# A change to a kernel

A Trainium2 kernel in raw Bass. Each change is traced through the code before it is run; then its result is given, and at the end why.

## The inputs

From the reference program:

~~~python
kernel_name = 'mk_flamingo_gated_d2_seqx_r4_02cdb5'
~~~

The reference program's inputs, by name, type and shape:

~~~text
x: float32 [16, 256, 256]
ctx_1024: float32 [16, 256, 256]
mask_B_ik0: int32 [16]
g_xattn: float32 [2]
g_ffn: float32 [2]
L0_xattn_Wq: float32 [256, 256]
L0_xattn_Wk: float32 [256, 256]
L0_xattn_Wv: float32 [256, 256]
L0_xattn_bv: float32 [256]
L0_xattn_Wo: float32 [256, 256]
L0_xattn_bo: float32 [256]
L0_ffn_gate_w: float32 [8, 256]
L0_ffn_up_w: float32 [8, 256, 256]
L0_ffn_up_b: float32 [8, 256]
L0_ffn_down_w: float32 [8, 256, 256]
L0_ffn_down_b: float32 [8, 256]
L0_ffn_sh_up_w: float32 [256, 256]
L0_ffn_sh_up_b: float32 [256]
L0_ffn_sh_down_w: float32 [256, 256]
L0_ffn_sh_down_b: float32 [256]
L1_xattn_W_q: float32 [256, 256]
L1_xattn_W_k: float32 [256, 256]
L1_xattn_W_v: float32 [256, 256]
L1_xattn_W_o: float32 [256, 256]
L1_ffn_Wp: float32 [256, 256]
L1_ffn_sim_matrix: float32 [8, 256]
L1_ffn_temperature: float32 []
L1_ffn_W1: float32 [8, 256, 1024]
L1_ffn_b1: float32 [8, 1024]
L1_ffn_W2: float32 [8, 1024, 256]
L1_ffn_b2: float32 [8, 256]
~~~

## The kernel

This version passes the check below. Parts that the changes do not touch are left out, as marked.

~~~python
from contextlib import ExitStack, nullcontext
import concourse.bass as bass
from concourse import mybir
P = 128
F32 = mybir.dt.float32
F32R = mybir.dt.float32r
BF16 = mybir.dt.bfloat16
I32 = mybir.dt.int32
U32 = mybir.dt.uint32
ALU = mybir.AluOpType
ACT = mybir.ActivationFunctionType
AX_X = mybir.AxisListType.X
# ... lines 13 to 15 left out
class Step:
    def __init__(self, pair, off, count):
        self.pair, self.off, self.count = pair, off, count
    def at(self, d):
        return self.pair * 2 + (self.off + d)
    def half(self, d):
        return self.pair + (self.off + d) // 2
    def par(self, d):
        return (self.off + d) % 2
    def has(self, d):
        return not isinstance(self.pair, int) or 0 <= self.at(d) < self.count
# ... lines 27 to 41 left out
def need(eng, sem, value, base=0):
    if isinstance(value, int) and value <= 0:
        return
    eng.wait_ge(sem, value + base)
# ... lines 46 to 50 left out
class Resident:
    def __init__(self, nc, ctx, tokens, width):
        def sb(name, shape, dt):
            return ctx.enter_context(nc.sbuf_tensor(name, shape, dt))
# ... lines 55 to 57 left out
        self.rows_sent = [[ctx.enter_context(nc.semaphore(f"rows_sent{layer}{n}")) for n in range(2)] for layer in range(2)]
# ... lines 59 to 61 left out
def clear_semaphores(nc, ctx_sems):
    with nc.Block() as block:
        @block.gpsimd
        def _(pool):
            for s in ctx_sems:
                pool.sem_clear(s)
def setup_phase(nc, keep, g_xattn, g_ffn):
    with ExitStack() as ctx:
# ... lines 70 to 74 left out
        def _(sp):
            for n, g in enumerate((g_xattn, g_ffn)):
                row = g.rearrange("(a n) -> a n", a=1)
                sp.dma_start(gates[:, 2 * n:2 * n + 2], row.to_broadcast((P, 2))).then_inc(gates_loaded, 16)
        @block.scalar
        def _(act):
# ... lines 81 to 83 left out
        def _(pool):
# ... lines 85 to 91 left out
TS = 256
# ... lines 93 to 102 left out
class Routed:
    def __init__(self, nc, ctx, layer, tokens, D, F):
        tag = f"t{layer}_"
        def sb(name, shape, dt=F32):
            return ctx.enter_context(nc.sbuf_tensor(tag + name, shape, dt))
# ... lines 108 to 115 left out
class ExpertWeights:
    def __init__(self, nc, ctx, layer, D, F):
        tag = f"t{layer}_"
        def sb(name, shape, dt=F32):
            return ctx.enter_context(nc.sbuf_tensor(tag + name, shape, dt))
        def sem(name):
            s = ctx.enter_context(nc.semaphore(tag + name))
            self.all_sems.append(s)
            return s
# ... lines 125 to 133 left out
    def load_first(self, eng, up_w, down_w, down_b):
# ... lines 135 to 137 left out
        eng.dma_start(self.down_bias[:], row.to_broadcast((P,) + tuple(down_b.shape))).then_inc(self.bias_loaded, 16)
def layer_phase(nc, keep, routed, layer, x_in, ctx_in, lens, weights, biases, F, up_b, gate, shared, load_experts, xs, x_acc):
    B, S, D = ctx_in.shape
    H, HD = 16, D // 16
    KC, TC = D // P, S // P
    causal = soft = layer == 0
    scale = HD ** -0.5
    PAIRS = ((0, 0), (1, 0), (2, 0), (0, 1), (1, 1), (0, 2))
    STACK = HD * len(PAIRS)
# ... lines 147 to 152 stand in the diff
    NP = 2 * GH
    PAD = VW - HD
    gate_col = layer
# ... lines 156 to 158 left out
    R = region_rows(tokens)
# ... lines 160 to 162 left out
    GW = E if soft else D + E
    J = tokens // TS
    all_sems = []
    with ExitStack() as ctx:
        def sb(name, shape, dt=F32):
            return ctx.enter_context(nc.sbuf_tensor(f"a{layer}_" + name, shape, dt))
        def pair(name, shape, dt=F32):
            return [sb(f"{name}{n}", shape, dt) for n in range(2)]
        def rsb(name, shape, dt=F32):
            return ctx.enter_context(nc.sbuf_tensor(f"r{layer}_" + name, shape, dt))
        def sem(name):
            s = ctx.enter_context(nc.semaphore(f"a{layer}_" + name))
            all_sems.append(s)
            return s
        def sems(name):
            return [sem(f"{name}{n}") for n in range(2)]
        def rsem(name):
            s = ctx.enter_context(nc.semaphore(f"r{layer}_" + name))
# ... lines 181 to 184 left out
        assert HH * HD == P
        ctx_rows = pair("ctx_rows", [P, TC, D])
        xn = pair("xn", [P, TC, D])
        xn_t = [pair(f"xn_t{n}_", [P, KC, S], F32R) for n in range(2)]
        ctx_t = [pair(f"ctx_t{n}_", [P, KC, S], F32R) for n in range(2)]
# ... lines 190 to 195 left out
        qk = sb("qk", [P, 2 * KC, S])
        rest = sb("rest", [P, 2 * KC, S])
        parts = pair("parts", [P, 2 * KC, 3, S], BF16)
        q_stack = pair("q_stack", [P, H, S], BF16)
        k_stack = pair("k_stack", [P, H, S], BF16)
# ... lines 201 to 209 stand in the diff
        den_recip = sb("den_recip", [P, KC, S])
        heads_t = pair("heads_t", [P, KC, S])
        if causal:
            mask_st = sb("mask_st", [P, 2, P], BF16)
            mask_ts = sb("mask_ts", [P, 2, P], BF16)
            bv_rows = sb("bv_rows", [P, KC, GH, 2, HD])
            bv_cols = sb("bv_cols", [P, KC, P])
            bo_rows = sb("bo_rows", [P, D])
        else:
            lens_i = sb("lens_i", [P, B], I32)
            lens_f = sb("lens_f", [P, B])
            iota_t = sb("iota_t", [P, S])
            neg_col = sb("neg_col", [P, 1])
            valid = sb("valid", [P, S])
            mask_row = pair("mask_row", [P, S], BF16)
# ... lines 225 to 297 left out
        stage = [ctx.enter_context(nc.psum_tensor(f"a{layer}_stage{n}", [P, 512], F32)) for n in range(2)]
# ... lines 299 to 310 left out
        bo_gated = sem("bo_gated")
# ... lines 312 to 332 left out
        k_done = sem("k_done")
        v_done = sem("v_done")
        q_ready = sem("q_ready")
        k_ready = sem("k_ready")
        v_ready = sem("v_ready")
        valid_done = sem("valid_done")
# ... lines 339 to 341 left out
        parts_ready = sem("parts_ready")
        stacked = [sems(f"stacked_half{n}_") for n in range(2)]
# ... lines 344 to 351 stand in the diff
        max_stacked = [sems(f"max_stacked_half{half}_") for half in range(2)]
        scores_t_done = sem("scores_t_done")
        probs_ready = sem("probs_ready")
        pv_done = sem("pv_done")
# ... lines 356 to 394 left out
        rows_sent = keep.rows_sent[layer]
        table_step = rsem("table_step")
        x_stored = rsem("x_stored")
        if soft:
# ... lines 399 to 407 left out
        N_CONSTS = 2 if causal else 1
        N_READY = 8
# ... lines 410 to 415 stand in the diff
        def stage_view(n):
            return stage[n % 2][:].rearrange("p (c h d) -> p c d h", c=KC * KC, d=HD) if n < 2 else stage[n % 2][:]
        def x_rows(b):
            at = b * TC
            return keep.x[:, at:at + TC, :] if isinstance(b, int) else keep.x[:, bass.ds(at, TC), :]
        block = ctx.enter_context(nc.Block())
        @block.sync
        def _(sp):
# ... lines 424 to 428 left out
            if causal:
                bv, bo = biases
                sp.dma_start(ctx_rows[1][:, 0], bv.rearrange("(a d) -> a d", a=1).to_broadcast((P, D))).then_inc(consts_loaded, 16)
                sp.dma_start(bo_rows[:], bo.rearrange("(a d) -> a d", a=1).to_broadcast((P, D))).then_inc(consts_loaded, 16)
            else:
                sp.dma_start(lens_i[:], lens.rearrange("(a n) -> a n", a=1).to_broadcast((P, B))).then_inc(consts_loaded, 16)
            sp.dma_start(up_b_rows[:], up_b.rearrange("e (c p) -> (e c) p", p=P)).then_inc(r_loaded, 16)
            if soft:
# ... lines 437 to 441 left out
                sp.dma_start(sh_down_bias[:], sh_down_b.rearrange("(a d) -> a d", a=1).to_broadcast((P, D))).then_inc(r_loaded, 16)
            else:
# ... lines 444 to 446 left out
                sp.dma_start(temp[:], temperature.rearrange("(a d) -> a d", a=1).to_broadcast((P, 1))).then_inc(r_loaded, 16)
            sp.wait_ge(consts_ready, N_READY)
            if causal:
                sp.wait_ge(bv_spread, 1)
            def store_x(i):
                b = i.at(-2) if soft else i.at(-1)
                sp.wait_ge(sh_added if soft else x_updated, b + 1)
                sp.dma_start(acc_tiles[b], x_rows(b)).then_inc(x_stored, 16)
            def step(i):
                if i.has(5):
                    need(sp, stats_done, i.at(3) + 1)
                    sp.dma_start(x_rows(i.at(5)), x_tiles[i.at(5)]).then_inc(x_loaded[i.par(5)], 16)
                if i.has(4):
                    need(sp, ctx_turned, i.at(2) + 1)
                    sp.dma_start(ctx_rows[i.par(4)][:], ctx_tiles[i.at(4)]).then_inc(ctx_loaded[i.par(4)], 16)
                if i.has(2):
                    p = i.par(2)
                    need(sp, parts_ready, i.at(2) + 1)
                    for half in range(2):
                        need(sp, scores_t_done, i.at(0) * H + HH * (half + 1))
                        hs = slice(half * HH, half * HH + HH)
                        at = 0
                        for q, k in PAIRS:
                            sp.dma_start(q_stack[p][at:at + HD, hs, :], parts[p][:, half, q, :]).then_inc(stacked[half][p], 16)
# ... lines 471 to 476 stand in the diff
                    store_x(i)
            pipeline(sp, step, B, FIRST, LAST, HEAD, TAIL)
# ... lines 479 to 486 left out
        def _(pool):
            for n in range(2):
                nc.gpsimd.memset(q_stack[n][STACK:P, :, :], 1.0).then_inc(ones_filled, 1)
# ... lines 490 to 492 left out
            if causal:
# ... lines 494 to 504 left out
            else:
                nc.gpsimd.iota(iota_t[:], pattern=[[1, S]], base=0, channel_multiplier=0,
                               allow_small_or_imprecise_dtypes=True).then_inc(consts_step, 1)
                nc.gpsimd.memset(neg_col[:], NEG_LO).then_inc(consts_step, 1)
                pool.wait_ge(consts_step, 3)
                nc.gpsimd.memset(neg_col[STACK:STACK + 1, :], NEG_HI).then_inc(consts_step, 1)
                pool.wait_ge(consts_step, 4)
            nc.gpsimd.memset(var_eps[:], 1.0).then_inc(consts_ready, 1)
            def rstd_of(b):
# ... lines 514 to 517 left out
                if causal:
                    pool.wait_ge(xn_ready, b + 1)
                    if isinstance(b, int) and b == 0:
                        pool.wait_ge(bo_gated, 1)
                    nc.gpsimd.tensor_tensor(x_rows(b), x_rows(b), bo_rows[:].unsqueeze(1).to_broadcast((P, TC, D)), ALU.add).then_inc(x_biased, 1)
# ... lines 523 to 537 left out
            nc.gpsimd.affine_select(out=before16[:], in_=before16[:], compare_op=ALU.is_gt, fill=0.0, base=0,
                                    pattern=[[1, P]], channel_multiplier=-1).then_inc(r_consts_step, 1)
            nc.gpsimd.iota(pad_rows[:, :, D + 1], pattern=[[P, TT]], base=tokens, channel_multiplier=1,
# ... lines 541 to 546 stand in the diff
                pool.wait_ge(sim_step, 2)
                nc.gpsimd.tensor_tensor(sim_rnorm[:], sim_ss_min[:], minus_half[0:E, 0:1], ALU.pow).then_inc(sim_step, 1)
            def route_rstd(i):
# ... lines 550 to 558 left out
            def bias_x(i):
                b = i.at(-1)
                pool.wait_ge(r_xn_ready, b + 1)
# ... lines 562 to 567 stand in the diff
                pool.wait_ge(rows_copied, b + 1)
                for k in range(2):
                    for c in range(TC):
                        pool.indirect_dma_start(out=xs, out_offset=bass.IndirectOffsetOnAxis(ap=slot[p][:, k, c:c + 1], axis=0),
                                                in_=rows[p][:, k, c, :], in_offset=None).then_inc(rows_sent[p], 16)
            def step(i):
                if i.has(2):
                    b, p = i.at(2), i.par(2)
                    pool.wait_ge(part_hi, b + 1)
                    nc.gpsimd.tensor_tensor(rest[:], qk[:], parts[p][:, :, 0, :], ALU.subtract).then_inc(part_rest, 1)
                if not soft and i.has(-2):
                    invert_norm(i)
                if i.has(2):
                    b, p = i.at(2), i.par(2)
                    pool.wait_ge(part_mid, b + 1)
                    nc.gpsimd.tensor_tensor(parts[p][:, :, 2, :], rest[:], parts[p][:, :, 1, :], ALU.subtract).then_inc(parts_ready, 1)
                if i.has(-1):
                    route_rstd(i)
                    if soft:
# ... lines 587 to 592 stand in the diff
            for n in range(2):
                pool.wait_ge(rows_sent[n], 16 * 2 * TC * B // 2)
        @block.vector
        def _(dve):
            for n in range(2):
                nc.vector.memset(v_pad[n][:], 0.0).then_inc(consts_ready, 1)
                nc.vector.memset(k_stack[n][STACK:P, :, :], 1.0).then_inc(consts_ready, 1)
            for at, value in ((0, 0.0), (PAD, 1.0), (PAD + HD, 0.0)):
                nc.vector.memset(ones_pad[:, at:at + HD], value).then_inc(consts_ready, 1)
            dve.wait_ge(consts_ready, N_READY)
            dve.wait_ge(consts_loaded, 16 * N_CONSTS)
            if causal:
                for m in range(KC):
                    src = ctx_rows[1][:, 0, m * P:(m + 1) * P].rearrange("p (half n d) -> p half n d", half=2, d=HD)
                    for half in range(2):
                        last = nc.vector.tensor_copy(bv_rows[:, m, :, half, :], src[:, half])
                last.then_inc(bv_spread, 1)
            else:
                nc.vector.tensor_copy(lens_f[:], lens_i[:]).then_inc(bo_gated, 1)
                dve.wait_ge(bo_gated, 1)
# ... lines 613 to 629 left out
            for c in range(KC):
                for m in range(KC):
                    src = w_rows[:, 3, c, m * P:(m + 1) * P].rearrange("p (half n d) -> p half n d", half=2, d=HD)
# ... lines 633 to 635 left out
            for n in range(3):
                dve.wait_ge(w_hi_done, n + 1)
                nc.vector.tensor_tensor(w_view(w_t[1], n), stage_view(n), w_view(w_t[0], n).bitcast(F32), ALU.subtract).then_inc(w_ready, 1)
# ... lines 639 to 642 left out
            if causal:
# ... lines 644 to 646 left out
                nc.vector.tensor_scalar(bo_rows[:], bo_rows[:], keep.tanh_gates[:, gate_col:gate_col + 1], None, ALU.mult).then_inc(bo_gated, 1)
            dve.wait_ge(r_consts_ready, 1)
            dve.wait_ge(r_loaded, 16 * N_LOADS)
            if soft:
                nc.vector.tensor_scalar(sh_down[:], sh_down[:], 0.5, None, ALU.mult)
                nc.vector.tensor_scalar(sh_down_bias[:], sh_down_bias[:], keep.tanh_gates[:, ffn_gate_col:ffn_gate_col + 1], None,
                                        ALU.mult).then_inc(prep_done, 1)
            else:
                dve.wait_ge(sim_step, 3)
                nc.vector.tensor_scalar(sim_unit[:], sim_rows[:], sim_rnorm[:, 0:1], None, ALU.mult).then_inc(sim_step, 1)
                nc.vector.reciprocal(temp_recip[:], temp[:]).then_inc(prep_done, 1)
                dve.wait_ge(prep_done, 1)
# ... lines 659 to 675 stand in the diff
                dve.wait_ge(pv_done, b * GROUPS + (m + 1) * 2)
                nc.vector.reciprocal(den_recip[:, m, cols], pv[m][:, S + part * P:S + part * P + P]).then_inc(recip_done, 1)
            def divide(i, d, m):
                b, p = i.at(d), i.par(d)
                need(dve, o_done, b - 1)
                dve.wait_ge(recip_done, (b * KC + m + 1) * TC)
                nc.vector.tensor_tensor(heads_t[p][:, m, :], pv[m][:, 0:S], den_recip[:, m, :], ALU.mult).then_inc(heads_t_ready, 1)
            def update_x(i):
                b = i.at(-1)
                dve.wait_ge(o_done, b + 1)
                if causal:
                    dve.wait_ge(x_biased, b + 1)
# ... lines 688 to 700 stand in the diff
                nc.vector.tensor_tensor(lo, bank[:], hi.bitcast(F32), ALU.subtract).then_inc(ready, 1)
            def row_maxima(i, h):
                dve.wait_ge(scores_done, i.at(1) * H + h + 1)
                bank = scores[h % 2]
                if causal:
                    nc.vector.reduce_max(row_max[:, 0, h:h + 1], bank[:, 0:P], AX_X)
                    nc.vector.reduce_max(row_max[:, 1, h:h + 1], bank[:, P:3 * P], AX_X).then_inc(maxed, 1)
                else:
                    nc.vector.reduce_max(row_max[:, :, h], bank[:].rearrange("p (c t) -> p c t", c=TC), AX_X).then_inc(maxed, 1)
            def split_max(i, half):
                b = i.at(1)
                n = 2 * b + half + 1
                hs = slice(half * HH, half * HH + HH)
                dve.wait_ge(maxed, b * H + HH * (half + 1))
# ... lines 715 to 727 stand in the diff
                for c in range(TC):
                    last = nc.vector.bn_stats(r_stats[:, c, :], keep.x[:, b * TC + c, :])
                last.then_inc(r_stats_done, 1)
# ... lines 731 to 735 left out
            def route_apply(i):
                b, p = i.at(-1), i.par(-1)
                dve.wait_ge(r_rstd_done, b + 1)
                need(dve, rows_sent[p], i.half(-1) * 16 * 2 * TC)
                for c in range(TC):
                    last = nc.vector.tensor_scalar(rows[p][:, 0, c, 0:D], keep.x[:, b * TC + c, :], r_mean_var[:, c, 0:1],
                                                   r_rstd[:, c:c + 1], ALU.subtract, ALU.mult)
# ... lines 743 to 752 left out
            def pick_top(i):
                wait_apart(dve, gate_copied if soft else scores_ready, i.at(-2) + 1, consts_ready, 1)
# ... lines 755 to 757 left out
            def pick_index(i):
# ... lines 759 to 763 left out
                nc.vector.tensor_tensor(below_top[:], top[:], top[:, :, 0:1].to_broadcast((P, TC, E)), ALU.subtract).then_inc(below_done, 1)
# ... lines 765 to 776 left out
            def sum_shares(i):
# ... lines 778 to 780 left out
                if soft:
# ... lines 782 to 785 left out
                    nc.vector.tensor_tensor(share[:], exps[:, :, 0:2], exp_recip[:].unsqueeze(2).to_broadcast((P, TC, 2)), ALU.mult).then_inc(share_step, 1)
                else:
                    nc.vector.tensor_tensor(share_sum[:], exps[:, :, 0], exps[:, :, 1], ALU.add).then_inc(share_step, 1)
            def weigh_rows(i):
# ... lines 790 to 802 left out
                nc.vector.tensor_copy(rows[p][:, :, :, D + 1], token_ids[:, bass.ds(b * TC, TC)].unsqueeze(1).to_broadcast((P, 2, TC))).then_inc(rows_ready, 1)
            def place_rows(i):
# ... lines 805 to 807 left out
                nc.vector.tensor_tensor(place[:], stage[1][:, 0:TC * E].rearrange("p (c e) -> p c e", c=TC),
                                        next_row[:].unsqueeze(1).to_broadcast((P, TC, E)), ALU.add).then_inc(placed, 1)
                dve.wait_ge(placed, b + 1)
                nc.vector.tensor_tensor(next_row[:], next_row[:], stage[1][:, TC * E:TC * E + E], ALU.add).then_inc(counted, 1)
                nc.vector.tensor_tensor(place_of[:].rearrange("p k c e -> p k (c e)"), one_hot[:].rearrange("p k c e -> p k (c e)"),
                                        place[:].rearrange("p c e -> p (c e)").unsqueeze(1).to_broadcast((P, 2, TC * E)), ALU.mult).then_inc(place_picked, 1)
# ... lines 814 to 819 left out
            def bend_hidden(i):
# ... lines 821 to 823 left out
                nc.vector.scalar_tensor_tensor(out=flat[0], in0=flat[1], scalar=1.0, in1=flat[0],
                                               op0=ALU.add, op1=ALU.mult).then_inc(sh_hidden_ready, 1)
            def add_shared(i):
# ... lines 827 to 830 left out
                nc.vector.scalar_tensor_tensor(out=at, in0=stage[1][:], scalar=keep.tanh_gates[:, ffn_gate_col:ffn_gate_col + 1],
                                               in1=at, op0=ALU.mult, op1=ALU.add).then_inc(sh_added, 1)
            def step(i):
# ... lines 834 to 837 left out
                if not causal and i.has(2):
                    evac_k(i)
                for h in range(H):
                    if h == 12 and i.has(4):
# ... lines 842 to 872 stand in the diff
                    if h == 10 and i.has(-1):
# ... lines 874 to 882 stand in the diff
                    if h == 12 and soft and i.has(-2):
                        bend_hidden(i)
# ... lines 885 to 888 left out
                    if h == 14 and i.has(4):
                        ln_apply(i.at(4), i.par(4))
# ... lines 891 to 900 stand in the diff
                steps[0] += 1
                ins.then_inc(table_step, 1)
                dve.wait_ge(table_step, steps[0])
            dve.wait_ge(counted, B)
            tail_step(nc.vector.tensor_tensor(pad_slot_f[:], next_row[:].unsqueeze(2).to_broadcast((P, E, TT)),
                                              pad_offset[:].unsqueeze(1).to_broadcast((P, E, TT)), ALU.add))
            nc.vector.tensor_copy(pad_slot[:], pad_slot_f[:])
            tail_step(nc.vector.tensor_tensor(count[:], next_row[:], region_start[:], ALU.subtract))
            tail_step(nc.vector.tensor_tensor(beyond[:], count[:].unsqueeze(2).to_broadcast((P, E, J)),
                                              full_steps[:].unsqueeze(1).to_broadcast((P, E, J)), ALU.is_gt))
# ... lines 911 to 915 left out
            tail_step(nc.vector.tensor_tensor(past[:], tile_iota[:].unsqueeze(2).to_broadcast((P, tiles, E)),
                                              ends[:].unsqueeze(1).to_broadcast((P, tiles, E)), ALU.is_ge))
            tail_step(nc.vector.reduce_sum(region[:], past[:], AX_X))
            tail_step(nc.vector.tensor_tensor(past_tiles[:], past[:], n_tiles[:].unsqueeze(1).to_broadcast((P, tiles, E)), ALU.mult))
            tail_step(nc.vector.reduce_sum(first_tile[:], past_tiles[:], AX_X))
            tail_step(nc.vector.tensor_tensor(in_region[:], tile_iota[:], first_tile[:], ALU.subtract))
            tail_step(nc.vector.tensor_scalar(row_f[:], region[:], float(R), None, ALU.mult))
# ... lines 923 to 933 left out
        def _(act):
            for n in range(3):
                act.wait_ge(w_turned, n + 1)
                nc.scalar.activation(w_view(w_t[0], n), stage_view(n), ACT.Copy).then_inc(w_hi_done, 1)
            act.wait_ge(w_turned, 4)
            nc.scalar.activation(wo_t[:].rearrange("p m d -> p (m d)"), stage[1][:], ACT.Copy).then_inc(wo_ready, 1)
# ... lines 940 to 942 left out
            if causal:
                act.wait_ge(bv_turned, 1)
                nc.scalar.activation(bv_cols[:].rearrange("p m c -> p (m c)"), stage[0][:, 0:KC * P], ACT.Copy).then_inc(bv_copied, 1)
            act.wait_ge(prep_turned, 1)
            nc.scalar.activation(routed.up_bias[:], stage[0][:, 0:E * FC], ACT.Copy).then_inc(prep_copied, 1)
            act.wait_ge(prep_turned, 2)
            if soft:
                nc.scalar.activation(gate_w[:], stage[1][:, 0:KC * E].rearrange("p (k e) -> p k e", k=KC), ACT.Copy).then_inc(prep_copied, 1)
                act.wait_ge(prep_turned, 3)
                nc.scalar.activation(sh_up_bias[:], stage[0][:, 0:KC], ACT.Copy)
                nc.scalar.activation(sh_half_bias[:], stage[0][:, 0:KC], ACT.Copy, scale=0.5).then_inc(prep_copied, 1)
                act.wait_ge(prep_copied, 3)
            else:
                nc.scalar.activation(gate_w[:, :, 0:D], stage[1][:].rearrange("p (k d) -> p k d", k=KC), ACT.Copy).then_inc(prep_copied, 1)
                act.wait_ge(prep_turned, 3)
                nc.scalar.activation(sim_t[:], stage[0][:, 0:KC * E].rearrange("p (k e) -> p k e", k=KC), ACT.Copy).then_inc(prep_copied, 1)
                act.wait_ge(prep_turned, 4)
                nc.scalar.activation(gate_w[:, :, D:D + E], stage[1][:, 0:KC * E].rearrange("p (k e) -> p k e", k=KC), ACT.Copy).then_inc(prep_copied, 1)
            def evac_q(i):
# ... lines 962 to 964 left out
                nc.scalar.activation(qk[:, 0:KC, :].rearrange("p c s -> p (c s)"), stage[0][:], ACT.Copy, scale=scale).then_inc(q_ready, 1)
            def evac_k(i):
                b = i.at(2)
                act.wait_ge(k_done, b + 1)
                nc.scalar.activation(qk[:, KC:2 * KC, :].rearrange("p c s -> p (c s)"), stage[0][:], ACT.Copy).then_inc(k_ready, 1)
            def evac_v(i):
                b, p = i.at(1), i.par(1)
                act.wait_ge(v_done, b + 1)
                need(act, pv_done, (b - 1) * GROUPS)
                nc.scalar.activation(v_pad[p][:, PAD:].rearrange("p (n w) -> p n w", w=VW)[:, :, 0:HD],
                                     stage[1][:].rearrange("p (n w) -> p n w", w=HD), ACT.Copy).then_inc(v_ready, 1)
            def cut_hi(i):
                b, p = i.at(2), i.par(2)
                act.wait_ge(q_ready, b + 1)
                act.wait_ge(k_ready, b + 1)
                for half in range(2):
                    need(act, stacked[half][p], i.half(2) * 16 * STACK_DMAS)
                nc.scalar.activation(parts[p][:, :, 0, :], qk[:], ACT.Copy).then_inc(part_hi, 1)
            def cut_mid(i):
                act.wait_ge(part_rest, i.at(2) + 1)
                nc.scalar.activation(parts[i.par(2)][:, :, 1, :], rest[:], ACT.Copy).then_inc(part_mid, 1)
# ... lines 986 to 998 stand in the diff
                need(act, q_done, b - 1)
                nc.scalar.activation(xn_t[p][0][:].rearrange("p c s -> p (c s)"), stage[0][:], ACT.Copy).then_inc(xn_hi_done, 1)
            def evac_ctx(i):
                b, p = i.at(3), i.par(3)
                act.wait_ge(ctx_turned, b + 1)
                need(act, v_done, b - 1)
                nc.scalar.activation(ctx_t[p][0][:].rearrange("p c s -> p (c s)"), stage[1][:], ACT.Copy).then_inc(ctx_hi_done, 1)
            def exponentials(i, h):
                b = i.at(0)
                width = 3 * P if causal else 4 * P
                act.wait_ge(scores_t_done, b * H + h + 1)
                if h % GH == 0:
                    need(act, pv_done, b * GROUPS + h // GH - 1)
                nc.scalar.activation(probs[h % NP][:, 0:width], scores_t[h % 2][:, 0:width], ACT.Exp).then_inc(probs_ready, 1)
            def evac_gate(i):
                b = i.at(-2)
                act.wait_ge(gate_done, b + 1)
                if soft:
                    need(act, index_done, b)
                    nc.scalar.activation(raw_scores[:], stage[1][:, 0:TC * E].rearrange("p (c e) -> p c e", c=TC), ACT.Copy).then_inc(gate_copied, 1)
                else:
# ... lines 1020 to 1023 left out
                    for c in range(TC):
                        last = nc.scalar.activation(raw_scores[:, c, :], stage[c][:, D:D + E], ACT.Copy)
# ... lines 1026 to 1039 left out
            def evac_route(i):
                b = i.at(-1)
                act.wait_ge(r_xn_turned, b + 1)
# ... lines 1043 to 1051 stand in the diff
                    evac_q(i)
                if i.has(0):
                    stack_max(i, 0, 1)
                if causal and i.has(2):
                    evac_k(i)
# ... lines 1057 to 1081 stand in the diff
            pipeline(act, step, B, FIRST, LAST, HEAD, TAIL)
        @block.tensor
        def _(pe):
# ... lines 1085 to 1102 left out
            if causal:
# ... lines 1104 to 1110 left out
            if soft:
# ... lines 1112 to 1120 left out
                pe.wait_ge(bo_gated, 1)
# ... lines 1122 to 1140 left out
            def turn(bank, src, done):
                for kc in range(KC):
                    for c in range(TC):
                        last = nc.tensor.transpose(bank[:, kc * S + c * P:kc * S + c * P + P], src(c, kc), keep.ident[:])
# ... lines 1145 to 1153 left out
            def project(bank, n, cols, done):
                for c in range(TC):
                    for kc in range(KC):
                        for w, x in TERMS:
                            last = nc.tensor.matmul(bank[:, c * D:(c + 1) * D], cols[x][:, kc, c * P:(c + 1) * P], w_t[w][:, n, kc, :],
                                                    start=(kc == 0 and (w, x) == TERMS[0]), stop=(kc == KC - 1 and (w, x) == TERMS[-1]))
# ... lines 1160 to 1166 stand in the diff
            def project_q(i):
                b, p = i.at(2), i.par(2)
                pe.wait_ge(xn_t_ready, b + 1)
                need(pe, max_t_ready, 2 * i.at(0) + 1)
                need(pe, r_xn_t_ready, i.upto(-2))
                project_t(stage[0], 0, xn_t[p], q_done)
            def turn_max_late(i):
                need(pe, ctx_t_ready, i.upto(2))
                if soft:
# ... lines 1176 to 1178 left out
                need(pe, v_ready, i.upto(0))
                need(pe, x_updated, i.at(-1))
                turn_max(i, 0, 1)
            def project_k(i):
                b, p = i.at(2), i.par(2)
                pe.wait_ge(ctx_t_ready, b + 1)
                pe.wait_ge(q_ready, b + 1)
                project_t(stage[0], 1, ctx_t[p], k_done)
# ... lines 1187 to 1266 left out
            def score_head(i, h):
                b, p = i.at(1), i.par(1)
                if h % HH == 0:
                    pe.wait_ge(stacked[h // HH][p], (i.half(1) + 1) * 16 * STACK_DMAS)
                need(pe, maxed, b * H + h - 1)
                bank, q, k = scores[h % 2], q_stack[p], k_stack[p]
                at = slice(0, STACK + MASK_ROWS)
                if causal:
# ... lines 1275 to 1280 left out
                    for c in range(TC):
                        last = nc.tensor.matmul(bank[:, c * S:(c + 1) * S], q[at, h, c * P:(c + 1) * P], k[at, h, :], start=True, stop=True)
                last.then_inc(scores_done, 1)
# ... lines 1284 to 1293 stand in the diff
                    nc.tensor.matmul(bank[:, P:2 * P], k[at, h, 0:P], q[at, h, P:S], start=True, stop=True)
                    nc.tensor.matmul(bank[:, 2 * P:3 * P], keep.ident16[:], mask_ts[:, 1, :], start=True, stop=False)
                    last = nc.tensor.matmul(bank[:, 2 * P:3 * P], k[at, h, P:S], q[at, h, P:S], start=False, stop=True)
# ... lines 1297 to 1300 left out
            def mix_group(i, d, g):
                b, p = i.at(d), i.par(d)
                pe.wait_ge(probs_ready, b * H + (g + 1) * GH)
                if g == 0:
                    pe.wait_ge(v_ready, b + 1)
# ... lines 1306 to 1308 left out
                own = PAD * (1 - half)
                for what in range(2):
                    for t in range(TC):
                        first, col = (t * P, t * S) if causal else (0, t * S)
                        for n in range(GH):
                            h = g * GH + n
                            at = own + (t * H + h) * VW
                            cols = v_pad[p][:, at:at + VW] if what == 0 else ones_pad[:, own:own + VW]
                            last = nc.tensor.matmul(bank[n * VW:(n + 1) * VW, what * S + first:what * S + S], cols,
                                                    probs[h % NP][:, col:col + S - first], start=(half == 0 and what == 0 and t == 0),
                                                    stop=(half == 1 and what == 1 and t == TC - 1), tile_position=(0, n * VW))
                last.then_inc(pv_done, 1)
            def step(i):
                if i.has(2):
                    project_q(i)
                if i.has(-1):
                    mix_group(i, -1, GROUPS - 1)
# ... lines 1326 to 1329 left out
                for h in range(H):
                    if i.has(1):
                        score_head(i, h)
                    if i.has(0):
# ... lines 1334 to 1352 stand in the diff
                    if h == 13 and i.has(-1):
                        turn_route(i)
                    if h == 15 and soft and i.has(-2):
# ... lines 1356 to 1358 left out
def expert_phase(nc, keep, routed, held, layer, F, act_func, up_w, down_w, down_b, xs, x_acc):
# ... lines 1360 to 1362 left out
    KC, FC = D // P, F // P
    tiles = tile_count(tokens)
    tag = f"e{layer}_"
# ... lines 1366 to 1369 left out
    with ExitStack() as ctx:
        def sb(name, shape, dt=F32):
            return ctx.enter_context(nc.sbuf_tensor(tag + name, shape, dt))
        def sem(name):
            s = ctx.enter_context(nc.semaphore(tag + name))
            all_sems.append(s)
            return s
# ... lines 1377 to 1390 left out
        def bank(name):
            return ctx.enter_context(nc.psum_tensor(tag + name, [P, 512], F32))
        turned = bank("turned")
# ... lines 1394 to 1434 left out
        def cut_weights_lo(eng, ops, e, n):
            eng.wait_ge(w_hi_done, e + 1)
            ops.tensor_tensor(up_lo[n][:], up[n][:], up_hi[n][:].bitcast(F32), ALU.subtract).then_inc(w_cut[n], 1)
            ops.tensor_tensor(down_lo[n][:], down[n][:], down_hi[n][:].bitcast(F32), ALU.subtract).then_inc(w_cut[n], 1)
# ... lines 1439 to 1443 left out
        def _(sp):
            def load_rows(t, n):
# ... lines 1446 to 1451 left out
                sp.dma_start(xs_rows[n][:], xs[bass.ds(row, TS), :].rearrange("(c p) w -> p c w", p=P)).then_inc(xs_loaded[n], 16)
# ... lines 1453 to 1470 left out
        def _(pool):
# ... lines 1472 to 1496 left out
        def _(dve):
            def turn_out(t, n):
                dve.wait_ge(xs_turned, t + 1)
                src = turned[:, 0:KC * TS]
                if split:
                    hi, lo = (parts[n][:].rearrange("p k s -> p (k s)") for parts in (xs_hi, xs_lo))
                    nc.vector.tensor_copy(hi, src).then_inc(xs_hi_done, 1)
                    dve.wait_ge(xs_hi_done, t + 1)
                    nc.vector.tensor_tensor(lo, src, hi.bitcast(F32), ALU.subtract).then_inc(xs_t_ready, 1)
                else:
                    nc.vector.tensor_copy(xs_t[n][:].rearrange("p k s -> p (k s)"), src).then_inc(xs_t_ready, 1)
            def cut_hidden(t):
                for g in range(N_BANKS):
                    hi, lo = (x[:, g * PER_BANK:(g + 1) * PER_BANK, :].rearrange("p k s -> p (k s)") for x in (hidden_hi, hidden_lo))
                    dve.wait_ge(hidden_hi_done, N_BANKS * t + g + 1)
                    nc.vector.tensor_tensor(lo, h_bank[g][:], hi.bitcast(F32), ALU.subtract).then_inc(hidden_cut, 1)
# ... lines 1513 to 1519 left out
            def step(i):
# ... lines 1521 to 1531 left out
                nc.vector.tensor_tensor(y_biased[p][:], y_bank[:].rearrange("p (c d) -> p c d", c=TT),
                                        down_bias[:, bass.ds(e, 1), :].to_broadcast((P, TT, D)), ALU.add).then_inc(bias_added, 1)
# ... lines 1534 to 1543 left out
        def _(act):
            def round_hidden(t, g):
# ... lines 1546 to 1548 left out
                nc.scalar.activation(hidden_hi[:, g * PER_BANK:(g + 1) * PER_BANK, :].rearrange("p k s -> p (k s)"),
                                     h_bank[g][:], ACT.Copy).then_inc(hidden_hi_done, 1)
            def step(i):
                t = i.at(0)
                e = expert_of(act, t)
                for fc in range(FC):
# ... lines 1555 to 1558 left out
                    nc.scalar.activation(out, h_bank[g][:, at:at + TS], act_func,
                                         bias=routed.up_bias[:, bass.ds(e * FC + fc, 1)]).then_inc(hidden_ready, 1)
# ... lines 1561 to 1565 left out
        def _(pe):
# ... lines 1567 to 1614 left out
def gated_flamingo(nc, p, out):
    x, ctx_in, lens = p["x"], p["ctx_1024"], p["mask_B_ik0"]
    B, S, D = x.shape
# ... lines 1618 to 1647 left out
def kernel(**inputs):
# ... lines 1649 to 1658 left out
    B, S, D = inputs["x"].shape
# ... lines 1660 to 1663 left out
~~~

## The check

Each version is built for the chip and then run in the instruction-level simulator with its race detector on. The run must end, and the outputs must be finite and agree with the reference within bounds. A version can fail by a data race, a semaphore race, a deadlock, NaN or inf, wrong values, a read of memory that it has not written, or a refusal by the build. The simulator fills memory that was never written with NaN and refuses most reads of bytes that still belong to an earlier tile.

## Change 1, to the kernel above

~~~diff
--- before.py
+++ after.py
@@ -147,6 +147,7 @@
     MASK_ROWS = 0 if causal else 2
     MAX_ROW = STACK + MASK_ROWS
     HH = H // 2
+    MP = 2
     VW = 2 * HD
     GH = P // VW
     GROUPS = H // GH
@@ -201,9 +202,8 @@
         v_pad = pair("v_pad", [P, PAD + TC * H * VW])
         ones_pad = sb("ones_pad", [P, PAD + HD + PAD])
         row_max = sb("row_max", [P, TC, H])
-        max_rest = sb("max_rest", [P, TC, H])
-        max_parts = sb("max_parts", [P, TC, 2, 3, HH], BF16)
-        max_t = [pair(f"max_t{half}_", [3 * HH, S], BF16) for half in range(2)]
+        max_parts = sb("max_parts", [P, TC, 2, MP, HH], BF16)
+        max_t = [pair(f"max_t{half}_", [MP * HH, S], BF16) for half in range(2)]
         probs = [sb(f"probs{n}", [P, 512]) for n in range(NP - 4)] + [w_rows[:, n].rearrange("p c d -> p (c d)") for n in range(4)]
         wo_rows = probs[0][:].rearrange("p (o m n half d) -> p o m n half d", o=KC, m=KC, n=GH, half=2)
         wo_t = sb("wo_t", [P, KC, D])
@@ -344,8 +344,6 @@
         scores_done = sem("scores_done")
         maxed = sem("maxed")
         max_hi = sem("max_hi")
-        max_r1 = sem("max_r1")
-        max_mid = sem("max_mid")
         max_ready = sem("max_ready")
         max_turned = sem("max_turned")
         max_t_ready = sem("max_t_ready")
@@ -410,6 +408,7 @@
         N_LOADS = 6 if soft else 4
         SHARES = 5 if soft else 2
         STACK_DMAS = 2 * len(PAIRS) + (0 if causal else 1)
+        GATE_AT, O_AT, V_AT, RANK_AT, CTX_AT = (1, 4, 6, 9, 12) if soft else (2, 5, 8, 10, 13)
         FIRST, LAST, HEAD, TAIL = -3, B + 1, B + 5, 0
         def w_view(w, n):
             return w[:, n].rearrange("p c (o d h) -> p (c o) d h", o=KC, d=HD) if n < 2 else w[:, n].rearrange("p c d -> p (c d)")
@@ -471,6 +470,7 @@
                             sp.dma_start(k_stack[p][at:at + HD, hs, :], parts[p][:, KC + half, k, :]).then_inc(stacked[half][p], 16)
                             at += HD
                         if not causal:
+                            need(sp, valid_done, 2 * i.at(2) + 2)
                             row = mask_row[p][STACK:STACK + 2, :].unsqueeze(1).to_broadcast((2, HH, S))
                             sp.dma_start(k_stack[p][STACK:STACK + 2, hs, :], row).then_inc(stacked[half][p], 16)
                 if i.has(-2 if soft else -1):
@@ -541,6 +541,8 @@
                            allow_small_or_imprecise_dtypes=True).then_inc(r_consts_step, 1)
             pool.wait_ge(r_consts_step, 6)
             nc.gpsimd.memset(r_rstd[:], 1.0).then_inc(r_consts_ready, 1)
+            if not causal:
+                pool.wait_ge(bo_gated, 1)
             if not soft:
                 pool.wait_ge(sim_step, 1)
                 nc.gpsimd.tensor_scalar(sim_ss_min[:], sim_ss[:], 1e-24, None, ALU.max).then_inc(sim_step, 1)
@@ -562,6 +564,13 @@
                 if isinstance(b, int) and b == 0:
                     pool.wait_ge(prep_done, 1)
                 nc.gpsimd.tensor_tensor(x_rows(b), x_rows(b), sh_down_bias[:].unsqueeze(1).to_broadcast((P, TC, D)), ALU.add).then_inc(sh_x_biased, 1)
+            def mark_valid(i):
+                b, p = i.at(3), i.par(3)
+                n = slice(b, b + 1)
+                need(pool, k_ready, b)
+                nc.gpsimd.tensor_scalar(valid[:], iota_t[:], lens_f[:, n], None, ALU.is_lt).then_inc(valid_done, 1)
+                need(pool, stacked[1][p], i.half(3) * 16 * STACK_DMAS)
+                nc.gpsimd.tensor_scalar(mask_row[p][:], iota_t[:], lens_f[:, n], neg_col[:, 0:1], ALU.is_ge, ALU.mult).then_inc(valid_done, 1)
             def send_rows(i):
                 b, p = i.at(-2), i.par(-2)
                 wait_apart(pool, rows_ready, b + 1, consts_ready, 1)
@@ -587,6 +596,8 @@
                         bias_x(i)
                 if i.has(4):
                     rstd_of(i.at(4))
+                if not causal and i.has(3):
+                    mark_valid(i)
                 if i.has(-2):
                     send_rows(i)
             pipeline(pool, step, B, FIRST, LAST, HEAD, TAIL)
@@ -659,17 +670,10 @@
             def evac_k(i):
                 b, p = i.at(2), i.par(2)
                 need(dve, part_rest, b)
-                if not causal:
-                    n = bass.ds(b, 1)
-                    nc.vector.tensor_scalar(valid[:], iota_t[:], lens_f[:, n], None, ALU.is_lt).then_inc(valid_done, 1)
-                    if i.has(0):
-                        dve.wait_ge(stacked[1][p], i.half(2) * 16 * STACK_DMAS)
-                    nc.vector.tensor_scalar(mask_row[p][STACK:STACK + 2, :], iota_t[STACK:STACK + 2, :], lens_f[STACK:STACK + 2, n],
-                                            neg_col[STACK:STACK + 2, :], ALU.is_ge, ALU.mult).then_inc(valid_done, 1)
-                    dve.wait_ge(valid_done, 2 * b + 2)
-                    dve.wait_ge(k_done, b + 1)
-                    nc.vector.tensor_tensor(qk[:, KC:2 * KC, :], stage[0][:].rearrange("p (c s) -> p c s", c=KC),
-                                            valid[:].unsqueeze(1).to_broadcast((P, KC, S)), ALU.mult).then_inc(k_ready, 1)
+                dve.wait_ge(valid_done, 2 * b + 2)
+                dve.wait_ge(k_done, b + 1)
+                nc.vector.tensor_tensor(qk[:, KC:2 * KC, :], stage[0][:].rearrange("p (c s) -> p c s", c=KC),
+                                        valid[:].unsqueeze(1).to_broadcast((P, KC, S)), ALU.mult).then_inc(k_ready, 1)
             def invert_dens(i, d, m, part):
                 b = i.at(d)
                 cols = slice(part * P, part * P + P)
@@ -688,13 +692,6 @@
                 at = x_rows(b).rearrange("p c d -> p (c d)")
                 nc.vector.scalar_tensor_tensor(out=at, in0=stage[1][:], scalar=keep.tanh_gates[:, gate_col:gate_col + 1],
                                                in1=at, op0=ALU.mult, op1=ALU.add).then_inc(x_updated, 1)
-            def evac_v(i):
-                b, p = i.at(1), i.par(1)
-                dve.wait_ge(v_done, b + 1)
-                need(dve, pv_done, (b - 1) * GROUPS)
-                out = v_pad[p][:, PAD:].rearrange("p (n w) -> p n w", w=VW)[:, :, 0:HD]
-                src = stage[1][:].rearrange("p (n w) -> p n w", w=HD)
-                nc.vector.tensor_copy(out, src).then_inc(v_ready, 1)
             def turned_lo(i, out, bank, hi_done, ready):
                 hi, lo = (x[:].rearrange("p c s -> p (c s)") for x in out[i.par(3)])
                 dve.wait_ge(hi_done, i.at(3) + 1)
@@ -715,13 +712,8 @@
                 need(dve, max_turned, n - 2)
                 nc.vector.tensor_scalar(max_parts[:, :, half, 0, :], row_max[:, :, hs], -1.0, None, ALU.mult).then_inc(max_hi, 1)
                 dve.wait_ge(max_hi, n)
-                nc.vector.scalar_tensor_tensor(out=max_rest[:, :, hs], in0=row_max[:, :, hs], scalar=-1.0, in1=max_parts[:, :, half, 0, :],
-                                               op0=ALU.mult, op1=ALU.subtract).then_inc(max_r1, 1)
-                dve.wait_ge(max_r1, n)
-                nc.vector.tensor_copy(max_parts[:, :, half, 1, :], max_rest[:, :, hs]).then_inc(max_mid, 1)
-                dve.wait_ge(max_mid, n)
-                nc.vector.tensor_tensor(max_parts[:, :, half, 2, :], max_rest[:, :, hs], max_parts[:, :, half, 1, :],
-                                        ALU.subtract).then_inc(max_ready, 1)
+                nc.vector.scalar_tensor_tensor(out=max_parts[:, :, half, 1, :], in0=row_max[:, :, hs], scalar=-1.0,
+                                               in1=max_parts[:, :, half, 0, :], op0=ALU.mult, op1=ALU.subtract).then_inc(max_ready, 1)
             def route_stats(i):
                 b = i.at(-1)
                 wait_apart(dve, x_updated, b + 1, consts_ready, 1)
@@ -842,31 +834,29 @@
                         dve.wait_ge(stats_done, i.at(4) + 1)
                     if i.has(1):
                         row_maxima(i, h)
-                    if h == 2 and not soft and i.has(-2):
+                    if h == GATE_AT + 1 and not soft and i.has(-2):
                         floor_ss(i)
-                    if h == 3 and i.has(-2):
+                    if h == GATE_AT + 2 and i.has(-2):
                         if not soft:
                             scale_scores(i)
                         pick_top(i)
-                    if h == 4 and i.has(-2):
+                    if h == GATE_AT + 3 and i.has(-2):
                         pick_index(i)
-                    if h == 5 and i.has(-2):
+                    if h == GATE_AT + 4 and i.has(-2):
                         index_to_float(i)
-                    if h == 5 and i.has(-1):
+                    if h == O_AT + 1 and i.has(-1):
                         update_x(i)
-                    if h == 6 and i.has(-2):
+                    if h == GATE_AT + 4 and i.has(-2):
                         mark_chosen(i)
-                    if h == 6 and i.has(-1):
+                    if h == O_AT + 2 and i.has(-1):
                         route_stats(i)
-                    if h == 7 and not causal and i.has(1):
-                        evac_v(i)
-                    if h == 7 and i.has(-1):
+                    if h == O_AT + 3 and i.has(-1):
                         route_mean(i)
                     if h == 8 and i.has(1):
                         split_max(i, 0)
                     if h == 9 and i.has(3):
                         turned_lo(i, xn_t, stage[0], xn_hi_done, xn_t_ready)
-                    if h == 10 and i.has(-2):
+                    if h == RANK_AT + 1 and i.has(-2):
                         place_rows(i)
                     if h == 10 and i.has(-2):
                         sum_shares(i)
@@ -874,9 +864,9 @@
                         route_apply(i)
                     if h == 11 and i.has(4):
                         ln_stats(i.at(4), i.half(4), i.par(4))
-                    if h == 11 and i.has(-2):
+                    if h == RANK_AT + 2 and i.has(-2):
                         sum_slots(i)
-                    if h == 13 and i.has(3):
+                    if h == CTX_AT + 1 and i.has(3):
                         turned_lo(i, ctx_t, stage[1], ctx_hi_done, ctx_t_ready)
                     if h == 12 and i.has(4):
                         ln_mean(i.at(4))
@@ -891,10 +881,10 @@
                     if h == 15 and i.has(0):
                         invert_dens(i, 0, 0, 1)
                         divide(i, 0, 0)
+                if i.has(1):
+                    split_max(i, 1)
                 if soft and i.has(-2):
                     add_shared(i)
-                if i.has(1):
-                    split_max(i, 1)
             pipeline(dve, step, B, FIRST, LAST, HEAD, TAIL)
             steps = [0]
             def tail_step(ins):
@@ -986,13 +976,11 @@
             def stack_max(i, d, half):
                 b, p = i.at(d), i.par(d)
                 act.wait_ge(max_turned, 2 * b + half + 1)
-                need(act, max_stacked[half][p], i.half(d) * 48)
+                need(act, max_stacked[half][p], i.half(d) * 16)
                 turned = max_t[half][p]
-                nc.scalar.activation(turned[:], stage[half][0:3 * HH, 0:S // 2].bitcast(BF16), ACT.Copy).then_inc(max_t_ready, 1)
+                nc.scalar.activation(turned[:], stage[half][0:MP * HH, 0:S // 2].bitcast(BF16), ACT.Copy).then_inc(max_t_ready, 1)
                 act.wait_ge(max_t_ready, 2 * b + half + 1)
-                for j in range(3):
-                    act.dma_start(q_stack[p][MAX_ROW + j:MAX_ROW + j + 1, half * HH:half * HH + HH, :],
-                                  turned[j * HH:(j + 1) * HH, :]).then_inc(max_stacked[half][p], 16)
+                act.dma_start(q_stack[p][MAX_ROW:MAX_ROW + MP, half * HH:half * HH + HH, :], turned[:]).then_inc(max_stacked[half][p], 16)
             def evac_xn(i):
                 b, p = i.at(3), i.par(3)
                 act.wait_ge(xn_turned, b + 1)
@@ -1043,9 +1031,9 @@
                 need(act, sh_up_done if soft else gate_done, b)
                 nc.scalar.activation(r_xn_t[:].rearrange("p k s -> p (k s)"), stage[0][:], ACT.Copy).then_inc(r_xn_t_ready, 1)
             def copy_rows(i):
-                b, p = i.at(-1), i.par(-1)
+                b, p = i.at(-2), i.par(-2)
                 act.wait_ge(r_xn_ready, b + 1)
-                need(act, rows_sent[p], i.half(-1) * 16 * 2 * TC)
+                need(act, rows_sent[p], i.half(-2) * 16 * 2 * TC)
                 nc.scalar.activation(rows[p][:, 1, :, 0:D], rows[p][:, 0, :, 0:D], ACT.Copy).then_inc(rows_copied, 1)
             def step(i):
                 if i.has(2):
@@ -1057,25 +1045,25 @@
                 for h in range(H):
                     if i.has(0):
                         exponentials(i, h)
-                    if h == 7 and causal and i.has(1):
+                    if h == V_AT + 1 and i.has(1):
                         evac_v(i)
                     if h == 1 and i.has(2):
                         cut_hi(i)
-                    if h == 1 and i.has(-2):
+                    if h == GATE_AT and i.has(-2):
                         evac_gate(i)
                     if h == 3 and soft and i.has(-2):
                         bend_up(i)
                     if h == 5 and i.has(2):
                         cut_mid(i)
-                    if h == 6 and i.has(-2):
+                    if h == GATE_AT + 5 and i.has(-2):
                         route_exps(i)
                     if h == 8 and i.has(3):
                         evac_xn(i)
-                    if h == 12 and i.has(3):
+                    if h == CTX_AT and i.has(3):
                         evac_ctx(i)
                     if h == 13 and i.has(1):
                         stack_max(i, 1, 0)
-                    if h == 13 and i.has(-1):
+                    if h == 10 and i.has(-2):
                         copy_rows(i)
                     if h == 14 and i.has(-1):
                         evac_route(i)
@@ -1160,7 +1148,7 @@
                 last.then_inc(done, 1)
             def turn_max(i, d, half):
                 wait_apart(pe, max_ready, 2 * i.at(d) + half + 1, consts_ready, N_READY)
-                turned = stage[half][0:3 * HH, 0:S // 2].bitcast(BF16)
+                turned = stage[half][0:MP * HH, 0:S // 2].bitcast(BF16)
                 for c in range(TC):
                     last = nc.tensor.transpose(turned[:, c * P:(c + 1) * P], max_parts[:, c, half].rearrange("p j h -> p (j h)"), keep.ident16[:])
                 last.then_inc(max_turned, 1)
@@ -1284,10 +1272,10 @@
             def score_head_t(i, h):
                 b, p = i.at(0), i.par(0)
                 if h % HH == 0:
-                    pe.wait_ge(max_stacked[h // HH][p], (i.half(0) + 1) * 48)
+                    pe.wait_ge(max_stacked[h // HH][p], (i.half(0) + 1) * 16)
                 need(pe, probs_ready, b * H + h - 1)
                 bank, q, k = scores_t[h % 2], q_stack[p], k_stack[p]
-                at = slice(0, MAX_ROW + 3)
+                at = slice(0, MAX_ROW + MP)
                 if causal:
                     nc.tensor.matmul(bank[:, 0:P], keep.ident16[:], mask_ts[:, 0, :], start=True, stop=False)
                     nc.tensor.matmul(bank[:, 0:P], k[at, h, 0:P], q[at, h, 0:P], start=False, stop=True)
@@ -1334,19 +1322,19 @@
                         score_head_t(i, h)
                         if h % GH == 1 and h > GH:
                             mix_group(i, 0, h // GH - 1)
-                    if h == 1 and i.has(-2):
+                    if h == GATE_AT and i.has(-2):
                         gate_rows_of(i)
                     if h == 2 and soft and i.has(-2):
                         shared_up(i)
-                    if h == 4 and i.has(-1):
+                    if h == O_AT and i.has(-1):
                         project_heads(i)
-                    if h == 6 and i.has(1):
+                    if h == V_AT and i.has(1):
                         project_v(i)
                     if h == 8 and i.has(3):
                         turn_xn(i)
-                    if h == 9 and i.has(-2):
+                    if h == RANK_AT and i.has(-2):
                         rank(i)
-                    if h == 12 and i.has(3):
+                    if h == CTX_AT and i.has(3):
                         turn_ctx(i)
                     if h == 12 and i.has(1):
                         turn_max_early(i)
~~~

### Trace

**1. Hunks in order.**
- `MP = 2`; `max_rest` dropped; `max_parts` and `max_t` shrink from 3 parts to 2; `max_r1` and `max_mid` dropped.
- `GATE_AT, O_AT, V_AT, RANK_AT, CTX_AT` are (1,4,6,9,12) for layer 0 and (2,5,8,10,13) for layer 1.
- sp: `valid_done` wait before the mask DMA. Pool: `bo_gated` wait and `mark_valid` (`valid`, `mask_row`).
- DVE: `evac_k` loses the mask work, `evac_v` goes, `split_max` shortens, head slots move, and `split_max(i, 1)` precedes `add_shared`.
- ACT: `stack_max` issues one DMA counting 16; `copy_rows` moves from at(-1), h 13 to at(-2), h 10; `evac_v` serves both layers.
- PE: 2-part transposes, `max_stacked` counts of 16, K rows `MAX_ROW + MP`, moved slots.

**2. Shapes of the maxima.** `stage` has 512 columns and `HH * HD == P`, consistent with HH=8, HD=16, D=S=256, KC=TC=2 and STACK=96. `turned` is [16, 256] bf16, its partition being j*8+h from `"p j h -> p (j h)"`. The destination `q_stack[p][96+mask:+2, 8 heads, :]` is [2, 8, 256], walked in the same order. Is the unequal rank legal? The untouched `q_stack[p][at:at + HD, hs, :]` against `parts[p][:, half, q, :]` is [16,8,256] against [128,256], the same kind of pairing. PE reads rows 0:98 in layer 0 and 0:100 in layer 1; every maximum row is written, and the old third row is no longer read.

**3. Counts.** For b=0 one DMA gives 16 and PE waits (0+1)*16. For b=2 ACT first waits 1*16, then PE waits 32. The full multiple of 16 is what the Trainium skill's DMA page requires for landed data. The self-wait on `max_t_ready` still precedes the DMA.

**4. Does losing the third part change values?** The two rows hold -max, hi plus bf16 remainder. Each query's shift is the same for all keys because the K side holds ones, and `ones_pad` sums the same probabilities, so a small shift error cancels in `divide`. A fully masked row has zeroed K and score NEG_HI+NEG_LO. Those are stored in bf16 mask rows, so two parts should cover the sum; the constants' lines are left out.

**5. Removed DVE waits.** `max_r1` also marked the read of `row_max` as finished. Can the next batch overwrite it too early? The last reader now increments `max_ready`. For half 0 PE waits on that in `turn_max_early`; for half 1 in `turn_max_late` at the next step's start. PE's later `scores_done` gates `row_maxima`, so the overwrite follows the read. The hi part is awaited by `dve.wait_ge(max_hi, n)`, and reuse of `max_parts` by `need(dve, max_turned, n - 2)`.

**6. `mark_valid`, first trips.** At step -3, at(3)=0. `lens_f` is covered by `pool.wait_ge(bo_gated, 1)`, `iota_t` and `neg_col` by `consts_step` 3 and 4. DVE writes `lens_f` after `consts_ready` 8, and Pool's share of that precedes its new wait, so startup has no cycle there. `valid_done` becomes 2, and `evac_k` for b=0 at step -2 waits 2. At step -2 Pool waits `k_ready` 1, raised by the same step's `evac_k`, before overwriting the single `valid`. Values then run 4, 6, up to 2B.

All steps -3..B+1 number B+5, which equals HEAD, with TAIL 0. This indicates integer batches, so `slice(b, b + 1)` is an ordinary slice. `pipeline` itself is left out.

**7. Reuse of `mask_row`.** Pool waits only on `stacked[1][p]`, while half 0's DMA also reads the row. Pool now runs a step earlier than DVE did. DMA issue order does not order completion, so is half 0 finished? For b=2 the old reader is batch 0=at(1). PE's `score_head(i, 0)` waits `stacked[0][p]`; DVE's `row_maxima` follows it. Pool's `rstd_of(i.at(4))` stands before `mark_valid` and its input comes from `ln_mean` at DVE h 12, after those maxima. The wait's own line is left out.

For b≥3 a printed path exists: `exponentials(i, 0)` waits on `scores_t_done`, issued after `score_head(i, 0)` on PE; `cut_mid` at ACT h 5 follows and raises `part_mid`; Pool waits for `part_mid`. This also covers b=B-1, where at(4) is absent. Half 0 is ordered.

**8. Mask DMA.** `need(sp, valid_done, 2 * i.at(2) + 2)` makes sp wait for the mask by name. For at(2)=3 the value is 8, raised by Pool one step earlier. That Pool step waits on DMAs sp issued the step before it, so no circle forms.

**9. Gpsimd operands.** Both `tensor_scalar` calls use SBUF only, with [P,1] fp32 scalars; full-partition output touches `mask_row` rows that no DMA reads. No PSUM operand is involved.

**10. `evac_v` on ACT.** ACT waits `v_done` and `pv_done` (b-1)*GROUPS, which covers batch b-2. PE issues that last group at the step's start. It runs at h 9 after `project_v` at h 8. Stage 1's order stays gate 2, heads 5, V 8, rank 10, ctx 13. The waits inside rank and ctx are left out, but the order of users is unchanged and `v_ready` keeps its count.

**11. Deadlock at h 12–14, layer 1.** PE issues `turn_max_early` (h 12), `turn_ctx`, then `turn_route` (h 13). ACT at h 13 runs `evac_ctx` before `stack_max(i, 1, 0)`. `turn_route` needs the latter's evacuation, and `turn_ctx` precedes it on PE, so the chain advances. DVE's `turned_lo` at h 14 follows; PE's head 13 needs maxima only through head 11.

Gate: PE and ACT at 2, DVE at 3 to 6, exponentials at 7; Pool's `invert_norm` needs only DVE h 3 and ACT h 1. Rank at 10, place at 11 and slots at 12 also go forward. Moving `mark_chosen` into the same h as `index_to_float` relies on its own wait, left out; the old intervening `row_maxima` supplied no completion wait for it either.

**12. `copy_rows`.** For batch b it now reads `rows[p][:, 0]` one step after `route_apply`. The overwrite by b+2 waits `rows_sent[p]`, and Pool sends only after `rows_copied` b+1. `weigh_rows` visibly writes column D+1, while the copy takes 0:D; its remaining lines are left out. At step B+1, at(-2)=B-1, so the last batch is copied and sent.

**13. Tail order.** `split_max(i, 1)` no longer waits behind `add_shared`. Its inputs are maxima alone, and PE's late transpose into stage 1 comes next step, so neither order blocks.

**14. Weighing.** No certain fault appears. The riskiest access is Pool's early overwrite of `mask_row`, closed by `need(pool, stacked[1][p], ...)` with the `part_mid` and `rstd_of` paths for half 0. The remaining doubt lies in waits inside lines left out. A pass is expected.

Verdict before the run: it passes the check (chance of passing: 82 in 100).

### Result

The version passed the check. It also gave the right result on a Trainium2 chip.

## Why change 1 passed

A near version failed with a data race:

~~~text
RaceCondition: Serialization hazard (Pool instruction with Q7 core 6 reading SBUF partitions 96-111 then Pool instruction with Q7 core 0 reading SBUF partitions 96-111): the earlier instruction completes at semaphore $103 >= 320 and engine Pool has only waited for $103 >= 256 when the current instruction issues; two Q7 cores both reading, or both writing, the same 16 SBUF partitions at the same time can corrupt data and hang the Pool engine (seen on trn2 hardware). Make the Pool engine wait for the earlier instruction's completion before it issues the current one.
Earlier instruction:
[cut]
~~~

From that version to this one:

~~~diff
--- before.py
+++ after.py
@@ -571,8 +571,5 @@
                 nc.gpsimd.tensor_scalar(valid[:], iota_t[:], lens_f[:, n], None, ALU.is_lt).then_inc(valid_done, 1)
                 need(pool, stacked[1][p], i.half(3) * 16 * STACK_DMAS)
-                need(pool, valid_done, 2 * b + 1)
-                nc.gpsimd.tensor_scalar(mask_row[p][STACK:STACK + 2, :], iota_t[STACK:STACK + 2, :], lens_f[STACK:STACK + 2, n],
-                                        neg_col[STACK:STACK + 2, :], ALU.is_ge, ALU.mult).then_inc(valid_done, 1)
-                need(pool, valid_done, 2 * b + 2)
+                nc.gpsimd.tensor_scalar(mask_row[p][:], iota_t[:], lens_f[:, n], neg_col[:, 0:1], ALU.is_ge, ALU.mult).then_inc(valid_done, 1)
             def send_rows(i):
                 b, p = i.at(-2), i.par(-2)
~~~

In a Pool compute instruction the Q7 cores are counted from the operand's start partition (settled fact), and successive Pool instructions are no barrier between cores (GPSIMD page). The weak spot is `mark_valid`, newly on Pool. The message states the deciding rule: two cores must not read, or write, the same 16 partitions at once.

The near version computed only `mask_row[p][STACK:STACK + 2, :]`. STACK is 96, so core 0 read partitions 96-111, which core 6 reads for a full-height instruction. `need(pool, valid_done, 2 * b + 1)` ordered the `valid` instruction before it, not the earlier instruction of the message.

The message's lines on the earlier instruction are cut. Likely it is the last scatter of `send_rows`: a batch adds 16 * 2 * TC = 64 to `rows_sent[p]`, 320 is five batches, and `copy_rows` waits for four, 256, before the `rows_copied` that Pool awaits. `valid` itself completes at an odd `valid_done`, so 320 cannot be its count.

The passing line writes `mask_row[p][:]` from `iota_t[:]`, `lens_f[:, n]` and `neg_col[:, 0:1]`, all starting at 0. Core k then stays on partitions 16k to 16k+15, and the two `valid_done` waits can go; the wait on `stacked[1][p]` stays. Before the change DVE computed these rows, without Q7 cores. The version also ran right on the chip.

The trace in hindsight. The forecast was right, but the risk the near version shows was never posed. Step 9 came closest: "full-partition output touches `mask_row` rows that no DMA reads" is true, yet it is taken as legality, not as what keeps each core on its own partitions. Step 14 ranked reuse of `mask_row` first instead; steps 7 and 8 close that soundly where lines are printed. Step 5's place for `turn_max_late`, step 7's `rstd_of` path, step 10's rank and ctx waits, step 11's `invert_norm` and `mark_chosen`, and step 12's `weigh_rows` rest on left-out lines. The pass settles those doubts and step 4's rounding for the check, and the chip run gave the right result.

To carry over. When elementwise work on a partition slice moves to Pool, compare its operands' start partition with earlier Pool instructions: a start other than theirs can put different Q7 cores on the same 16 partitions, both reading or both writing, and then needs a wait on the earlier completion or an explicit drain, or, where theirs start at 0, a full-height operand.
